# Two masked graph-attention layers, each with residual and layer normalisation

A Trainium2 kernel in raw Bass, and a series of changes to it. Each change is traced through the code, then its result is given.

The kernel first folds each layer's weights into two matrices, `a` and `c`, and then treats every pair of layer and graph as one item, interleaved by `item_order`. `run_slots` walks the items as a pipeline: eight slots are unrolled, a `Fori` loop repeats eight more per trip, and the rest are unrolled, while the engines between them handle items `k + 1`, `k`, `k - 1` and `k - 2` in slot `k`. The tensor engine does transposes and three-term products of high and low halves, the scalar engine copies high halves and runs `Exp` and `Square`, the vector engine forms low halves, masked row minima and `y`, and `gpsimd` adds the residual bias and finishes the normalisation. Many buffers alternate by `n2`, `b2` or `b4`, and explicit semaphores, counted by item number in `wait_items`, by graph number or by load, order reuse between engines. The sync engine reloads `x_in` and `adj_in` four graphs ahead and stores `x_out`.

## The inputs

The reference program's inputs, by name, type and shape:

~~~text
x: float32 [32, 256, 256]
adj: int32 [32, 256, 256]
L0_gnn_Wq: float32 [256, 256]
L0_gnn_Wk: float32 [256, 256]
L0_gnn_Wv: float32 [256, 256]
L0_gnn_Wo: float32 [256, 256]
L0_gnn_bo: float32 [256]
L0_gnn_gamma: float32 [256]
L0_gnn_beta: float32 [256]
L1_gnn_Wq: float32 [256, 256]
L1_gnn_Wk: float32 [256, 256]
L1_gnn_Wv: float32 [256, 256]
L1_gnn_Wo: float32 [256, 256]
L1_gnn_bo: float32 [256]
L1_gnn_gamma: float32 [256]
L1_gnn_beta: float32 [256]
~~~

## The kernel

This version passes the check below.

~~~python
from contextlib import ExitStack
import concourse.bass as bass
from concourse import mybir
F32 = mybir.dt.float32
F32R = mybir.dt.float32r
BF16 = mybir.dt.bfloat16
I32 = mybir.dt.int32
ALU = mybir.AluOpType
ACT = mybir.ActivationFunctionType
P = 128
EPS = 1e-5
MASKED = 2.0 ** 127
LAYERS = 2
DMA = 16
class Item:
    def __init__(self, layer, n, b, n2, b2, b4, round):
        self.layer, self.n, self.b = layer, n, b
        self.n2, self.b2, self.b4, self.round = n2, b2, b4, round
def item_order(graphs):
    order = [(0, 0), (0, 1), (0, 2), (0, 3), (1, 0), (1, 1)]
    for b in range(4, graphs - 2):
        order += [(0, b), (1, b - 2)]
    return order + [(0, graphs - 2), (0, graphs - 1)] + [(1, b) for b in range(graphs - 4, graphs)]
def gnn_two_layers(nc, x, adj, weights, out):
    B, L, D = x.shape
    LC, DC = L // P, D // P
    assert (LC, DC) == (2, 2)
    ORDER = item_order(B)
    ITEMS = len(ORDER)
    POS = {pair: k for k, pair in enumerate(ORDER)}
    FIRST, BODY = 8, 8
    TURNS = (ITEMS - FIRST - 8) // BODY
    assert all(ORDER[k + BODY * t] == (ORDER[k][0], ORDER[k][1] + BODY // 2 * t)
               for k in range(FIRST - 2, FIRST + BODY + 1) for t in range(TURNS))
    DRAIN = 2
    SCALE = -1.0 / float(D) ** 0.5
    ROOT_D = float(D) ** 0.5
    def item(k, turn):
        if not 0 <= k < ITEMS:
            return None
        layer, b = ORDER[k]
        return Item(layer, n=turn * BODY + k, b=turn * (BODY // 2) + b, n2=k % 2, b2=b % 2, b4=b % 4,
                    round=turn + b // 4)
    def wait_items(eng, sem, it, lag=0):
        if isinstance(it.n, int) and it.n - lag + 1 <= 0:
            return
        eng.wait_ge(sem, it.n + (1 - lag))
    def run_slots(eng, slot):
        for k in range(FIRST):
            slot(k, 0)
        with eng.Fori(0, TURNS) as turn:
            for k in range(FIRST, FIRST + BODY):
                slot(k, turn)
        for k in range(FIRST + BODY * TURNS, ITEMS + DRAIN):
            slot(k, 0)
    with ExitStack() as ctx:
        def sb(name, shape, dt=F32):
            return ctx.enter_context(nc.sbuf_tensor(name, shape, dt))
        def bank(name):
            return ctx.enter_context(nc.psum_tensor(name, [P, 2, 256], F32))
        def sem(name):
            return ctx.enter_context(nc.semaphore(name))
        ident = sb("ident", [P, P])
        minus_half = sb("minus_half", [P, LC])
        d_eps = sb("d_eps", [P, LC])
        a_hi = [sb(f"a_hi{l}", [P, DC, D], F32R) for l in range(LAYERS)]
        a_lo = [sb(f"a_lo{l}", [P, DC, D], F32R) for l in range(LAYERS)]
        c_hi = [sb(f"c_hi{l}", [P, DC, D], F32R) for l in range(LAYERS)]
        c_lo = [sb(f"c_lo{l}", [P, DC, D], F32R) for l in range(LAYERS)]
        bo = [sb(f"bo{l}", [P, LC, D]) for l in range(LAYERS)]
        gamma = [sb(f"gamma{l}", [P, LC, D]) for l in range(LAYERS)]
        beta = [sb(f"beta{l}", [P, LC, D]) for l in range(LAYERS)]
        w_in = {(l, w): sb(f"w_{w}{l}", [P, DC, D]) for l in range(LAYERS) for w in ("Wq", "Wk", "Wv", "Wo")}
        w_t = {w: sb(f"wt_{w}", [P, DC, D]) for w in ("Wq", "Wk", "Wv")}
        x_in = [sb(f"x_in{i}", [P, LC, D]) for i in range(4)]
        adj_in = [sb(f"adj_in{i}", [P, LC, L], I32) for i in range(4)]
        mask = [sb(f"mask{i}", [P, LC, L], BF16) for i in range(4)]
        x_mid = [sb(f"x_mid{i}", [P, LC, D]) for i in range(2)]
        x_out = sb("x_out", [P, LC, D])
        xt_hi = [sb(f"xt_hi{i}", [P, DC, L], F32R) for i in range(2)]
        xt_lo = [sb(f"xt_lo{i}", [P, DC, L], F32R) for i in range(2)]
        g_hi = sb("g_hi", [P, DC, L], F32R)
        g_lo = sb("g_lo", [P, DC, L], F32R)
        v_hi = [sb(f"v_hi{i}", [P, LC, D], F32R) for i in range(2)]
        v_lo = [sb(f"v_lo{i}", [P, LC, D], F32R) for i in range(2)]
        prob = sb("prob", [P, LC, L])
        pt_hi = sb("pt_hi", [P, LC, L], F32R)
        pt_lo = sb("pt_lo", [P, LC, L], F32R)
        x_bias = [sb(f"x_bias{i}", [P, LC, D]) for i in range(2)]
        y = [sb(f"y{i}", [P, LC, D]) for i in range(2)]
        centred = [sb(f"centred{i}", [P, LC, D]) for i in range(2)]
        normal = [sb(f"normal{i}", [P, LC, D]) for i in range(2)]
        square = [sb(f"square{i}", [P, LC, D]) for i in range(2)]
        neg_max = [sb(f"neg_max{i}", [P, LC]) for i in range(2)]
        row_sum = [sb(f"row_sum{i}", [P, LC]) for i in range(2)]
        row_inv = [sb(f"row_inv{i}", [P, LC]) for i in range(2)]
        y_sum = [sb(f"y_sum{i}", [P, LC]) for i in range(2)]
        neg_mean = [sb(f"neg_mean{i}", [P, LC]) for i in range(2)]
        square_sum = [sb(f"square_sum{i}", [P, LC]) for i in range(2)]
        var_eps = [sb(f"var_eps{i}", [P, LC]) for i in range(2)]
        rstd = [sb(f"rstd{i}", [P, LC]) for i in range(2)]
        ps_xt, ps_g, ps_v, ps_s, ps_pt, ps_o, ps_w0, ps_w1 = (
            bank(n) for n in ("ps_xt", "ps_g", "ps_v", "ps_s", "ps_pt", "ps_o", "ps_w0", "ps_w1"))
        ps_w = [ps_w0, ps_w1]
        w_loaded = [sem(f"w_loaded{l}") for l in range(LAYERS)]
        vec_loaded = sem("vec_loaded")
        x_loaded = [sem(f"x_loaded{i}") for i in range(4)]
        adj_loaded = [sem(f"adj_loaded{i}") for i in range(4)]
        stored = sem("stored")
        ident_zero, ident_done, consts_done, gamma_done = (
            sem(n) for n in ("ident_zero", "ident_done", "consts_done", "gamma_done"))
        w_psum, w_copied, w_hi_done, w_lo_done = (sem(n) for n in ("w_psum", "w_copied", "w_hi_done", "w_lo_done"))
        xt_psum, g_psum, v_psum, s_psum, pt_psum, o_psum = (
            sem(n) for n in ("xt_psum", "g_psum", "v_psum", "s_psum", "pt_psum", "o_psum"))
        xt_hi_done, g_hi_done, v_hi_done, pt_hi_done = (
            sem(n) for n in ("xt_hi_done", "g_hi_done", "v_hi_done", "pt_hi_done"))
        xt_lo_done, g_lo_done, v_lo_done, pt_lo_done = (
            sem(n) for n in ("xt_lo_done", "g_lo_done", "v_lo_done", "pt_lo_done"))
        s_masked, prob_done, inv_done, y_done, mean_done, square_done = (
            sem(n) for n in ("s_masked", "prob_done", "inv_done", "y_done", "mean_done", "square_done"))
        x_bias_done, centred_done, var_done, rstd_done, normal_done = (
            sem(n) for n in ("x_bias_done", "centred_done", "var_done", "rstd_done", "normal_done"))
        mask_done, mid_done, out_done = sem("mask_done"), sem("mid_done"), sem("out_done")
        x_rows = x.rearrange("b (c p) d -> b p c d", p=P)
        adj_rows = adj.rearrange("b (c p) m -> b p c m", p=P)
        out_rows = out.rearrange("b (c p) d -> b p c d", p=P)
        block = ctx.enter_context(nc.Block())
        @block.sync
        def _(sp):
            def load_x(b, slot):
                sp.dma_start(x_in[slot][:], x_rows[b]).then_inc(x_loaded[slot], DMA)
            def load_adj(b, slot):
                sp.dma_start(adj_in[slot][:], adj_rows[b]).then_inc(adj_loaded[slot], DMA)
            def load_weights(l):
                for w in ("Wq", "Wk", "Wv", "Wo"):
                    sp.dma_start(w_in[l, w][:], weights[l, w].rearrange("(c p) n -> p c n", p=P)
                                 ).then_inc(w_loaded[l], DMA)
            load_weights(0)
            load_x(0, 0)
            load_adj(0, 0)
            load_weights(1)
            for l in range(LAYERS):
                for tile, name in ((bo, "bo"), (gamma, "gamma"), (beta, "beta")):
                    for c in range(LC):
                        sp.dma_start(tile[l][:, c, :], weights[l, name].partition_broadcast(P)
                                     ).then_inc(vec_loaded, DMA)
            for b in range(1, 4):
                load_x(b, b)
                load_adj(b, b)
            def slot(k, turn):
                old = item(k - 2, turn)
                if old is not None and old.layer == 0 and ORDER[k - 2][1] + 4 < B:
                    wait_items(sp, xt_psum, old)
                    wait_items(sp, x_bias_done, old)
                    load_x(old.b + 4, old.b4)
                    sp.wait_ge(mask_done, old.b + 1)
                    load_adj(old.b + 4, old.b4)
                if old is not None and old.layer == 1:
                    sp.wait_ge(out_done, old.b + 1)
                    sp.dma_start(out_rows[old.b], x_out[:]).then_inc(stored, DMA)
            run_slots(sp, slot)
            sp.wait_ge(stored, DMA * B)
        @block.tensor
        def _(pe):
            def transpose4(dst, src):
                for f in range(2):
                    for r in range(2):
                        last = nc.tensor.transpose(dst[:, f, r * P:(r + 1) * P], src[:, r, f * P:(f + 1) * P],
                                                   ident[:])
                return last
            def product(dst, lhs_hi, lhs_lo, rhs_hi, rhs_lo):
                for r in range(2):
                    rows = slice(r * P, (r + 1) * P)
                    terms = [(h, g, f) for f in range(2)
                             for h, g in ((lhs_lo, rhs_hi), (lhs_hi, rhs_lo), (lhs_hi, rhs_hi))]
                    for i, (h, g, f) in enumerate(terms):
                        last = nc.tensor.matmul(dst[:, r, :], h[:, f, rows], g[:, f, :],
                                                start=(i == 0), stop=(i == len(terms) - 1))
                return last
            pe.wait_ge(ident_done, 1)
            def bank_of_step(step):
                l, i = divmod(step - 2, 5)
                if i < 3 and step >= 2:
                    pe.wait_ge(w_copied, 3 * l + i + 1)
                elif step >= 2:
                    pe.wait_ge(w_lo_done, 2 * l + i - 2)
                return ps_w[step % 2]
            for l in range(LAYERS):
                pe.wait_ge(w_loaded[l], 4 * DMA)
                for i, w in enumerate(("Wq", "Wk", "Wv")):
                    transpose4(bank_of_step(5 * l + i), w_in[l, w]).then_inc(w_psum, 1)
                for i, lhs, rhs, copies in ((3, w_t["Wq"], w_t["Wk"], 2), (4, w_t["Wv"], w_in[l, "Wo"], 3)):
                    dst = bank_of_step(5 * l + i)
                    pe.wait_ge(w_copied, 3 * l + copies)
                    for r in range(2):
                        for f in range(2):
                            last = nc.tensor.matmul(dst[:, r, :], lhs[:, f, r * P:(r + 1) * P], rhs[:, f, :],
                                                    start=(f == 0), stop=(f == 1))
                    last.then_inc(w_psum, 1)
            def transpose_x(it):
                if it.layer == 0:
                    pe.wait_ge(x_loaded[it.b4], it.round * DMA + DMA)
                else:
                    pe.wait_ge(mid_done, it.b + 1)
                wait_items(pe, xt_lo_done, it, lag=1)
                transpose4(ps_xt, x_in[it.b4] if it.layer == 0 else x_mid[it.b2]).then_inc(xt_psum, 1)
            def slot(k, turn):
                it, before, after = item(k, turn), item(k - 1, turn), item(k + 1, turn)
                if it is not None:
                    xh, xl = xt_hi[it.n2], xt_lo[it.n2]
                    wait_items(pe, xt_lo_done, it)
                    product(ps_g, a_hi[it.layer], a_lo[it.layer], xh, xl).then_inc(g_psum, 1)
                if before is not None:
                    wait_items(pe, prob_done, before)
                    transpose4(ps_pt, prob).then_inc(pt_psum, 1)
                if after is not None:
                    transpose_x(after)
                if it is not None:
                    wait_items(pe, v_lo_done, it, lag=1)
                    product(ps_v, xh, xl, c_hi[it.layer], c_lo[it.layer]).then_inc(v_psum, 1)
                    wait_items(pe, g_lo_done, it)
                    product(ps_s, g_hi, g_lo, xh, xl).then_inc(s_psum, 1)
                if before is not None:
                    wait_items(pe, pt_lo_done, before)
                    wait_items(pe, v_lo_done, before)
                    wait_items(pe, y_done, before, lag=1)
                    product(ps_o, pt_hi, pt_lo, v_hi[before.n2], v_lo[before.n2]).then_inc(o_psum, 1)
            pe.wait_ge(w_lo_done, 2 * LAYERS)
            transpose_x(item(0, 0))
            run_slots(pe, lambda k, turn: slot(k, turn) if k <= ITEMS else None)
        @block.scalar
        def _(act):
            for l in range(LAYERS):
                act.wait_ge(w_psum, 5 * l + 4)
                nc.scalar.activation(a_hi[l][:], ps_w[(5 * l + 3) % 2][:], ACT.Copy, scale=SCALE).then_inc(w_hi_done, 1)
                act.wait_ge(w_psum, 5 * l + 5)
                nc.scalar.activation(c_hi[l][:], ps_w[(5 * l + 4) % 2][:], ACT.Copy).then_inc(w_hi_done, 1)
            def high_half(it, psum_ready, dst, src, done):
                wait_items(act, psum_ready, it)
                nc.scalar.activation(dst[:], src[:], ACT.Copy).then_inc(done, 1)
            def slot(k, turn):
                it, before, after, old = (item(k + d, turn) for d in (0, -1, 1, -2))
                if it is not None:
                    high_half(it, g_psum, g_hi, ps_g, g_hi_done)
                if before is not None:
                    high_half(before, pt_psum, pt_hi, ps_pt, pt_hi_done)
                if after is not None:
                    high_half(after, xt_psum, xt_hi[after.n2], ps_xt, xt_hi_done)
                if old is not None:
                    wait_items(act, mean_done, old)
                    for c in range(LC):
                        last = nc.scalar.activation(square[old.n2][:, c, :], y[old.n2][:, c, :], ACT.Square,
                                                    bias=neg_mean[old.n2][:, c:c + 1],
                                                    accum_out=square_sum[old.n2][:, c:c + 1])
                    last.then_inc(square_done, 1)
                if it is not None:
                    high_half(it, v_psum, v_hi[it.n2], ps_v, v_hi_done)
                    wait_items(act, s_masked, it)
                    for c in range(LC):
                        last = nc.scalar.activation(prob[:, c, :], ps_s[:, c, :], ACT.Exp, scale=-1.0,
                                                    bias=neg_max[it.n2][:, c:c + 1],
                                                    accum_out=row_sum[it.n2][:, c:c + 1])
                    last.then_inc(prob_done, 1)
            high_half(item(0, 0), xt_psum, xt_hi[0], ps_xt, xt_hi_done)
            run_slots(act, slot)
        @block.vector
        def _(dve):
            nc.vector.memset(minus_half[:], -0.5).then_inc(consts_done, 1)
            nc.vector.memset(d_eps[:], D * EPS).then_inc(consts_done, 1)
            for l in range(LAYERS):
                for i, w in enumerate(("Wq", "Wk", "Wv")):
                    dve.wait_ge(w_psum, 5 * l + i + 1)
                    nc.vector.tensor_copy(w_t[w][:], ps_w[(5 * l + i) % 2][:]).then_inc(w_copied, 1)
                for i, (hi, lo, s) in enumerate(((a_hi, a_lo, SCALE), (c_hi, c_lo, 1.0))):
                    dve.wait_ge(w_hi_done, 2 * l + i + 1)
                    nc.vector.scalar_tensor_tensor(lo[l][:], ps_w[(5 * l + 3 + i) % 2][:], s,
                                                   hi[l][:].bitcast(F32), ALU.mult, ALU.subtract).then_inc(w_lo_done, 1)
            def low_half(it, hi_done, dst, src, hi, done):
                wait_items(dve, hi_done, it)
                nc.vector.tensor_tensor(dst[:], src[:], hi[:].bitcast(F32), ALU.subtract).then_inc(done, 1)
            def slot(k, turn):
                it, before, after, old = (item(k + d, turn) for d in (0, -1, 1, -2))
                if old is not None:
                    wait_items(dve, square_done, old, lag=2)
                    wait_items(dve, inv_done, old)
                    wait_items(dve, o_psum, old)
                    wait_items(dve, x_bias_done, old)
                    for c in range(LC):
                        last = nc.vector.scalar_tensor_tensor(y[old.n2][:, c, :], ps_o[:, c, :],
                                                              row_inv[old.n2][:, c:c + 1], x_bias[old.n2][:, c, :],
                                                              ALU.mult, ALU.add, accum_out=y_sum[old.n2][:, c:c + 1])
                    last.then_inc(y_done, 1)
                    wait_items(dve, y_done, old)
                    nc.vector.tensor_scalar(neg_mean[old.n2][:], y_sum[old.n2][:], -1.0 / D, None,
                                            ALU.mult).then_inc(mean_done, 1)
                    wait_items(dve, normal_done, old, lag=2)
                    wait_items(dve, mean_done, old)
                    for c in range(LC):
                        last = nc.vector.scalar_tensor_tensor(centred[old.n2][:, c, :], y[old.n2][:, c, :],
                                                              neg_mean[old.n2][:, c:c + 1], gamma[old.layer][:, c, :],
                                                              ALU.add, ALU.mult)
                    last.then_inc(centred_done, 1)
                if it is not None:
                    low_half(it, g_hi_done, g_lo, ps_g, g_hi, g_lo_done)
                if before is not None:
                    low_half(before, pt_hi_done, pt_lo, ps_pt, pt_hi, pt_lo_done)
                if after is not None:
                    low_half(after, xt_hi_done, xt_lo[after.n2], ps_xt, xt_hi[after.n2], xt_lo_done)
                if it is not None:
                    wait_items(dve, s_psum, it)
                    dve.wait_ge(mask_done, it.b + 1)
                if before is not None:
                    nc.vector.reciprocal(row_inv[before.n2][:], row_sum[before.n2][:]).then_inc(inv_done, 1)
                if it is not None:
                    for c in range(LC):
                        last = nc.vector.tensor_tensor_reduce(out=ps_s[:, c, :], in0=ps_s[:, c, :],
                                                              in1=mask[it.b4][:, c, :], scale=1.0, scalar=3.0e38,
                                                              op0=ALU.add, op1=ALU.min,
                                                              accum_out=neg_max[it.n2][:, c:c + 1])
                    last.then_inc(s_masked, 1)
                    low_half(it, v_hi_done, v_lo[it.n2], ps_v, v_hi[it.n2], v_lo_done)
                if after is not None and after.layer == 0:
                    make_mask(after)
            def make_mask(it):
                dve.wait_ge(adj_loaded[it.b4], it.round * DMA + DMA)
                nc.vector.tensor_scalar(mask[it.b4][:], adj_in[it.b4][:], 0.0, MASKED, ALU.is_equal,
                                        ALU.mult).then_inc(mask_done, 1)
            make_mask(item(0, 0))
            low_half(item(0, 0), xt_hi_done, xt_lo[0], ps_xt, xt_hi[0], xt_lo_done)
            run_slots(dve, slot)
        @block.gpsimd
        def _(pool):
            nc.gpsimd.memset(ident[:], 0.0).then_inc(ident_zero, 1)
            pool.wait_ge(ident_zero, 1)
            nc.gpsimd.affine_select(out=ident[:], in_=ident[:], compare_op=ALU.not_equal, fill=1.0, base=0,
                                    pattern=[[-1, P]], channel_multiplier=1).then_inc(ident_done, 1)
            pool.wait_ge(vec_loaded, 6 * LC * DMA)
            for l in range(LAYERS):
                nc.gpsimd.tensor_scalar(gamma[l][:], gamma[l][:], ROOT_D, None, ALU.mult).then_inc(gamma_done, 1)
            pool.wait_ge(gamma_done, LAYERS)
            pool.wait_ge(consts_done, 2)
            def slot(k, turn):
                it, old = item(k, turn), item(k - 2, turn)
                if old is not None:
                    wait_items(pool, square_done, old)
                    nc.gpsimd.tensor_tensor(var_eps[old.n2][:], square_sum[old.n2][:], d_eps[:],
                                            ALU.add).then_inc(var_done, 1)
                    wait_items(pool, var_done, old)
                    nc.gpsimd.tensor_tensor(rstd[old.n2][:], var_eps[old.n2][:], minus_half[:],
                                            ALU.pow).then_inc(rstd_done, 1)
                if it is not None:
                    if it.layer == 0:
                        pool.wait_ge(x_loaded[it.b4], it.round * DMA + DMA)
                    else:
                        pool.wait_ge(mid_done, it.b + 1)
                    wait_items(pool, y_done, it, lag=2)
                    src = x_in[it.b4] if it.layer == 0 else x_mid[it.b2]
                    nc.gpsimd.tensor_tensor(x_bias[it.n2][:], src[:], bo[it.layer][:],
                                            ALU.add).then_inc(x_bias_done, 1)
                if old is not None:
                    z = normal[old.n2]
                    wait_items(pool, rstd_done, old)
                    wait_items(pool, centred_done, old)
                    nc.gpsimd.tensor_tensor(z[:], centred[old.n2][:],
                                            rstd[old.n2][:].unsqueeze(2).to_broadcast([P, LC, D]),
                                            ALU.mult).then_inc(normal_done, 1)
                    wait_items(pool, normal_done, old)
                    if old.layer == 0:
                        if (1, ORDER[k - 2][1] - 2) in POS:
                            wait_items(pool, xt_psum, old, lag=k - 2 - POS[1, ORDER[k - 2][1] - 2])
                        nc.gpsimd.tensor_tensor(x_mid[old.b2][:], z[:], beta[0][:], ALU.add).then_inc(mid_done, 1)
                    else:
                        if not isinstance(old.b, int) or old.b > 0:
                            pool.wait_ge(stored, old.b * DMA)
                        nc.gpsimd.tensor_tensor(x_out[:], z[:], beta[1][:], ALU.add).then_inc(out_done, 1)
            run_slots(pool, slot)
_WEIGHTS = ["Wq", "Wk", "Wv", "Wo", "bo", "gamma", "beta"]
def kernel(**inputs):
    import numpy as _np
    import concourse.bacc as _bacc
    from concourse import mybir as _mybir
    from concourse.bass_utils import run_bass_kernel_spmd as _run
    nc = _bacc.Bacc("TRN2", target_bir_lowering=False, num_devices=1)
    arrays = {}
    def dram_in(name):
        a = _np.ascontiguousarray(inputs[name])
        arrays[f"in_{name}_dram"] = a
        return nc.dram_tensor(f"in_{name}_dram", a.shape, _mybir.dt.from_np(a.dtype), kind="ExternalInput").ap()
    x, adj = dram_in("x"), dram_in("adj")
    weights = {(l, w): dram_in(f"L{l}_gnn_{w}") for l in range(LAYERS) for w in _WEIGHTS}
    out = nc.dram_tensor("out_dram", inputs["x"].shape, _mybir.dt.float32, kind="ExternalOutput").ap()
    gnn_two_layers(nc, x, adj, weights, out)
    r = _run(nc, [arrays], core_ids=[0])
    return r.results[0]["out_dram"]
~~~

## The check

Each version is built for the chip and then run in the instruction-level simulator with its race detector on. The run must end, and the outputs must be finite and agree with the reference within bounds. A version can fail by a data race (a PSUM bank conflict among them), a semaphore race, a deadlock, NaN or inf, wrong values, a read of memory that it has not written, or a refusal by the build. The simulator fills memory that was never written with NaN and refuses most reads of bytes that still belong to an earlier tile.

## Change 1, to the kernel above

~~~diff
--- before.py
+++ after.py
@@ -340,7 +340,8 @@
             pool.wait_ge(gamma_done, LAYERS)
             pool.wait_ge(consts_done, 2)
             def slot(k, turn):
-                it, old = item(k, turn), item(k - 2, turn)
+                it, after, old = item(k, turn), item(k + 1, turn), item(k - 2, turn)
+                makes_mask = after is not None and after.layer == 0
                 if old is not None:
                     wait_items(pool, square_done, old)
                     nc.gpsimd.tensor_tensor(var_eps[old.n2][:], square_sum[old.n2][:], d_eps[:],
@@ -354,6 +355,12 @@
                     else:
                         pool.wait_ge(mid_done, it.b + 1)
                     wait_items(pool, y_done, it, lag=2)
+                    if makes_mask:
+                        pool.wait_ge(adj_loaded[after.b4], after.round * DMA + DMA)
+                        wait_items(pool, s_masked, it, lag=1)
+                if old is not None:
+                    wait_items(pool, rstd_done, old)
+                if it is not None:
                     src = x_in[it.b4] if it.layer == 0 else x_mid[it.b2]
                     nc.gpsimd.tensor_tensor(x_bias[it.n2][:], src[:], bo[it.layer][:],
                                             ALU.add).then_inc(x_bias_done, 1)
~~~

In the `gpsimd` `slot`, waits on `adj_loaded`, on `s_masked` with lag 1 and on `rstd_done` are added before the `x_bias` add, while the vector engine still makes the masks. Two things are to be checked: whether `s_masked` can reach the awaited count without an `x_bias_done` that this wait holds back, and whether the `adj_loaded` load awaited for `after` is issued without needing that same `x_bias` add.

In Pool slot k, `wait_items(pool, s_masked, it, lag=1)` asks for a count of k, meaning items 0 to k−1. The vector engine issues item k−1's reduction in its slot k−1, where the `x_bias_done` in front of it is for item k−3, already issued by Pool in slot k−3. From k = 2 the older wait `wait_items(pool, y_done, it, lag=2)` asks for item k−2's `y`, which heads vector slot k. The Trainium skill's page "PSUM — Partial Sum Buffer" calls that queue strict FIFO, so the reduction is already in front of what Pool awaited before. At k = 1, vector slot 0 has no `old`.

Graphs 1 to 3 load before the slots. Graph 4 is item 6, awaited in Pool slot 5 at 32; sync issues it in slot 2 after `x_bias_done` 1. Graphs 5 to 7 are issued in sync slots 3 to 5 after `x_bias_done` 2 to 4, and are awaited from Pool slot 7 on. Graph b ≥ 8 is loaded in sync slot 2b−8, needing Pool's add of slot 2b−10 and outputs up to Pool slot 2b−9; Pool awaits it in slot 2b−3, or 2b−4 for the last graph. The `rstd_done` count comes from the `pow` earlier in the same slot. Every wait is met.

Verdict: it passes the check.

Result: the version passed the check.

## Change 2, on top of change 1

~~~diff
--- before.py
+++ after.py
@@ -1,4 +1,5 @@
 from contextlib import ExitStack
+from types import SimpleNamespace
 import concourse.bass as bass
 from concourse import mybir
 F32 = mybir.dt.float32
@@ -39,8 +40,8 @@
         if not 0 <= k < ITEMS:
             return None
         layer, b = ORDER[k]
-        return Item(layer, n=turn * BODY + k, b=turn * (BODY // 2) + b, n2=k % 2, b2=b % 2, b4=b % 4,
-                    round=turn + b // 4)
+        return SimpleNamespace(layer=layer, n=turn * BODY + k, b=turn * (BODY // 2) + b,
+                               round=turn + b // 4, n2=k % 2, b2=b % 2, b4=b % 4)
     def wait_items(eng, sem, it, lag=0):
         if isinstance(it.n, int) and it.n - lag + 1 <= 0:
             return
@@ -88,8 +89,7 @@
         pt_lo = sb("pt_lo", [P, LC, L], F32R)
         x_bias = [sb(f"x_bias{i}", [P, LC, D]) for i in range(2)]
         y = [sb(f"y{i}", [P, LC, D]) for i in range(2)]
-        centred = [sb(f"centred{i}", [P, LC, D]) for i in range(2)]
-        normal = [sb(f"normal{i}", [P, LC, D]) for i in range(2)]
+        y_gamma = [sb(f"y_gamma{i}", [P, LC, D]) for i in range(2)]
         square = [sb(f"square{i}", [P, LC, D]) for i in range(2)]
         neg_max = [sb(f"neg_max{i}", [P, LC]) for i in range(2)]
         row_sum = [sb(f"row_sum{i}", [P, LC]) for i in range(2)]
@@ -118,8 +118,8 @@
             sem(n) for n in ("xt_lo_done", "g_lo_done", "v_lo_done", "pt_lo_done"))
         s_masked, prob_done, inv_done, y_done, mean_done, square_done = (
             sem(n) for n in ("s_masked", "prob_done", "inv_done", "y_done", "mean_done", "square_done"))
-        x_bias_done, centred_done, var_done, rstd_done, normal_done = (
-            sem(n) for n in ("x_bias_done", "centred_done", "var_done", "rstd_done", "normal_done"))
+        x_bias_done, var_done, rstd_done, centred, scaled = (
+            sem(n) for n in ("x_bias_done", "var_done", "rstd_done", "centred", "scaled"))
         mask_done, mid_done, out_done = sem("mask_done"), sem("mid_done"), sem("out_done")
         x_rows = x.rearrange("b (c p) d -> b p c d", p=P)
         adj_rows = adj.rearrange("b (c p) m -> b p c m", p=P)
@@ -281,7 +281,7 @@
             def slot(k, turn):
                 it, before, after, old = (item(k + d, turn) for d in (0, -1, 1, -2))
                 if old is not None:
-                    wait_items(dve, square_done, old, lag=2)
+                    wait_items(dve, scaled, old, lag=2)
                     wait_items(dve, inv_done, old)
                     wait_items(dve, o_psum, old)
                     wait_items(dve, x_bias_done, old)
@@ -293,13 +293,6 @@
                     wait_items(dve, y_done, old)
                     nc.vector.tensor_scalar(neg_mean[old.n2][:], y_sum[old.n2][:], -1.0 / D, None,
                                             ALU.mult).then_inc(mean_done, 1)
-                    wait_items(dve, normal_done, old, lag=2)
-                    wait_items(dve, mean_done, old)
-                    for c in range(LC):
-                        last = nc.vector.scalar_tensor_tensor(centred[old.n2][:, c, :], y[old.n2][:, c, :],
-                                                              neg_mean[old.n2][:, c:c + 1], gamma[old.layer][:, c, :],
-                                                              ALU.add, ALU.mult)
-                    last.then_inc(centred_done, 1)
                 if it is not None:
                     low_half(it, g_hi_done, g_lo, ps_g, g_hi, g_lo_done)
                 if before is not None:
@@ -319,13 +312,6 @@
                                                               accum_out=neg_max[it.n2][:, c:c + 1])
                     last.then_inc(s_masked, 1)
                     low_half(it, v_hi_done, v_lo[it.n2], ps_v, v_hi[it.n2], v_lo_done)
-                if after is not None and after.layer == 0:
-                    make_mask(after)
-            def make_mask(it):
-                dve.wait_ge(adj_loaded[it.b4], it.round * DMA + DMA)
-                nc.vector.tensor_scalar(mask[it.b4][:], adj_in[it.b4][:], 0.0, MASKED, ALU.is_equal,
-                                        ALU.mult).then_inc(mask_done, 1)
-            make_mask(item(0, 0))
             low_half(item(0, 0), xt_hi_done, xt_lo[0], ps_xt, xt_hi[0], xt_lo_done)
             run_slots(dve, slot)
         @block.gpsimd
@@ -334,6 +320,11 @@
             pool.wait_ge(ident_zero, 1)
             nc.gpsimd.affine_select(out=ident[:], in_=ident[:], compare_op=ALU.not_equal, fill=1.0, base=0,
                                     pattern=[[-1, P]], channel_multiplier=1).then_inc(ident_done, 1)
+            def make_mask(b4):
+                nc.gpsimd.tensor_scalar(mask[b4][:], adj_in[b4][:], 0.0, MASKED, ALU.is_equal,
+                                        ALU.mult).then_inc(mask_done, 1)
+            pool.wait_ge(adj_loaded[0], DMA)
+            make_mask(0)
             pool.wait_ge(vec_loaded, 6 * LC * DMA)
             for l in range(LAYERS):
                 nc.gpsimd.tensor_scalar(gamma[l][:], gamma[l][:], ROOT_D, None, ALU.mult).then_inc(gamma_done, 1)
@@ -364,14 +355,17 @@
                     src = x_in[it.b4] if it.layer == 0 else x_mid[it.b2]
                     nc.gpsimd.tensor_tensor(x_bias[it.n2][:], src[:], bo[it.layer][:],
                                             ALU.add).then_inc(x_bias_done, 1)
-                if old is not None:
-                    z = normal[old.n2]
-                    wait_items(pool, rstd_done, old)
-                    wait_items(pool, centred_done, old)
-                    nc.gpsimd.tensor_tensor(z[:], centred[old.n2][:],
-                                            rstd[old.n2][:].unsqueeze(2).to_broadcast([P, LC, D]),
-                                            ALU.mult).then_inc(normal_done, 1)
-                    wait_items(pool, normal_done, old)
+                    if makes_mask:
+                        make_mask(after.b4)
+                if old is not None:
+                    yy, z = y[old.n2], y_gamma[old.n2]
+                    for c in range(LC):
+                        last = nc.gpsimd.tensor_scalar(yy[:, c, :], yy[:, c, :], neg_mean[old.n2][:, c:c + 1],
+                                                       rstd[old.n2][:, c:c + 1], ALU.add, ALU.mult)
+                    last.then_inc(centred, 1)
+                    wait_items(pool, centred, old)
+                    nc.gpsimd.tensor_tensor(z[:], yy[:], gamma[old.layer][:], ALU.mult).then_inc(scaled, 1)
+                    wait_items(pool, scaled, old)
                     if old.layer == 0:
                         if (1, ORDER[k - 2][1] - 2) in POS:
                             wait_items(pool, xt_psum, old, lag=k - 2 - POS[1, ORDER[k - 2][1] - 2])
~~~

Mask making, the centring and the `gamma` multiply move to `gpsimd`, which now normalises `y` in place and writes `y_gamma`; `item` returns a `SimpleNamespace`. Two things are to be checked: whether the `s_masked` wait with lag 1 covers the last read of `mask[after.b4]` before its rewrite, and whether every access to `y` and `neg_mean` is ordered by `rstd_done` and `scaled`.

The vector engine reads a graph's mask twice, once per layer. Graph 0 is items 0 and 4; graph 4 reuses `mask[0]`, is item 6, and is made in Pool slot 5, where lag 1 asks for `s_masked` 5, covering items 0 to 4. For b from 1 to g−6, with g graphs in all, layer 1 of graph b is item 2b+3, while graph b+4 is made in slot 2b+5 behind items 0 to 2b+4. The last graph g−1 is item 2g−5, made in slot 2g−6 behind items up to 2g−7, exactly where (1, g−5) sits. Every rewrite follows the last read.

For item n the vector engine writes `y`, then `neg_mean`, and raises `mean_done`. The scalar engine's `Square` waits for that, reads both and raises `square_done`. Pool awaits it, forms `rstd`, and awaits `rstd_done` n+1 before normalising `yy` in place, so both earlier users are finished. The `gamma` multiply awaits `centred`, then raises `scaled`. Item n+2 reuses the buffers, and its `wait_items(dve, scaled, old, lag=2)` asks for n+1, ahead of both new writes. All accesses are ordered. The new waits close no circle either: Pool slot k needs nothing of the vector engine past `neg_mean` in vector slot k, while the vector engine awaits that Pool slot's mask in slot k+1 and its `scaled` in slot k+2.

Verdict: it passes the check.

Result: the version passed the check.

## Change 3, on top of change 2

~~~diff
--- before.py
+++ after.py
@@ -13,10 +13,6 @@
 MASKED = 2.0 ** 127
 LAYERS = 2
 DMA = 16
-class Item:
-    def __init__(self, layer, n, b, n2, b2, b4, round):
-        self.layer, self.n, self.b = layer, n, b
-        self.n2, self.b2, self.b4, self.round = n2, b2, b4, round
 def item_order(graphs):
     order = [(0, 0), (0, 1), (0, 2), (0, 3), (1, 0), (1, 1)]
     for b in range(4, graphs - 2):
@@ -307,7 +303,7 @@
                 if it is not None:
                     for c in range(LC):
                         last = nc.vector.tensor_tensor_reduce(out=ps_s[:, c, :], in0=ps_s[:, c, :],
-                                                              in1=mask[it.b4][:, c, :], scale=1.0, scalar=3.0e38,
+                                                              in1=mask[it.b4][:, c, :], scale=1.0, scalar=MASKED,
                                                               op0=ALU.add, op1=ALU.min,
                                                               accum_out=neg_max[it.n2][:, c:c + 1])
                     last.then_inc(s_masked, 1)
~~~

The class `Item` is deleted, and the `scalar` of the masking `tensor_tensor_reduce` changes from `3.0e38` to `MASKED`. Two things are to be checked: whether `MASKED` as the start of the `ALU.min` reduction leaves `neg_max` equal to the minimum of each row of `ps_s`, wholly masked rows included, and whether no remaining line names `Item`.

The mask tile holds 0 or `MASKED`, which is 2^127, a power of two and so exact in `BF16` and in fp32. Just below 2^127 the fp32 spacing is 2^103, so adding an ordinary score leaves a masked entry at exactly 2^127. In a row with an open entry, that entry's score is far below 2^127, so the start never wins and `neg_max` is the row minimum. In a wholly masked row all 256 entries are 2^127, equal to the start, and the minimum is again 2^127. `Exp` has `scale=-1.0` and bias `neg_max`, applied as one fused multiply-add according to the Trainium skill's page "ScalarE: Activation LUTs". Its argument is 0 across that row, `row_sum` is 256 and the reciprocal is 1/256.

In the version it starts from, `item` returns `SimpleNamespace(layer=layer, n=turn * BODY + k, ...)`, imported from `types`. That return was where `Item` had been built. The namespace carries `layer`, `n`, `b`, `round`, `n2`, `b2` and `b4`, the same seven fields as the class, and `wait_items` and the slots read these as attributes. Both places hold.

Verdict: it passes the check.

Result: the version passed the check.
